# Bounds handling of the indirect gate-row gathers in the six-layer recurrent kernel

A Trainium2 kernel in raw Bass, reviewed for correctness before it was run.

## The reference

~~~python
import numpy as np
import jax
import jax.numpy as jnp
def _softmax(x, axis=-1):
    return jax.nn.softmax(x, axis=axis)
def _gelu(x):
    return jax.nn.gelu(x, approximate=True)
def _silu(x):
    return jax.nn.silu(x)
def _sigmoid(x):
    return jax.nn.sigmoid(x)
def _layernorm(x, axis=-1, eps=1e-05):
    m = jnp.mean(x, axis=axis, keepdims=True)
    v = jnp.var(x, axis=axis, keepdims=True)
    return (x - m) / jnp.sqrt(v + eps)
def _scatter_add(tgt, idx, src, axis=0):
    return tgt.at[idx].add(src)
def _segment_sum(src, seg, n):
    return jax.ops.segment_sum(src, seg, n)
kernel_name = 'mk_rec_standalone_d1_rec_r8_3430cf'
def setup_inputs(seed: int=0):
    np.random.seed(seed)
    _w = jnp.asarray
    def _rec_inputs():
        import jax
        import jax.numpy as jnp
        _rk = jax.random.key(seed)
        r_state = -0.000928989 + 1.00043 * jax.random.normal(jax.random.fold_in(_rk, 1), (1024, 256), jnp.float32)
        r_token = jax.random.randint(jax.random.fold_in(_rk, 2), (1024,), 49, 31986, jnp.int32)
        return (r_state, r_token)
    r_state, r_token = _rec_inputs()
    def _L0_rec_setup():
        import jax, jax.numpy as jnp
        import numpy as np
        VOCAB = 4000
        HIDDEN = 256
        NLAYERS = 6
        BATCH = 512
        key = jax.random.key(seed)
        k1, k2, k3, k4 = jax.random.split(key, 4)
        state = jax.random.normal(k1, (BATCH, HIDDEN), dtype=jnp.float32)
        token = jax.random.randint(k2, (BATCH,), 0, VOCAB, dtype=jnp.int32)
        ih = jax.random.normal(k3, (NLAYERS, VOCAB, HIDDEN), dtype=jnp.float32) * 0.02
        hh = jax.random.normal(k4, (NLAYERS, HIDDEN, HIDDEN), dtype=jnp.float32) * 0.02
        return {'state': state, 'token': token, 'ih': ih, 'hh': hh}
    _L0_rec_all = _L0_rec_setup()
    _L0_rec_in = {k: v for k, v in _L0_rec_all.items() if k in ('ih', 'hh')}
    del _L0_rec_all
    return {'r_state': r_state, 'r_token': r_token, 'L0_rec_ih': _L0_rec_in['ih'], 'L0_rec_hh': _L0_rec_in['hh']}
def reference(r_state, r_token, L0_rec_ih, L0_rec_hh):
    import jax
    import jax.numpy as jnp
    def _L0_rec_ref(state, token, ih, hh):
        import jax, jax.numpy as jnp
        import numpy as np
        VOCAB = 4000
        HIDDEN = 256
        NLAYERS = 6
        BATCH = 512
        n_layers = ih.shape[0]
        for i in range(n_layers):
            gate = ih[i][token]
            state = jnp.tanh(state + jnp.matmul(state, hh[i]) * gate)
        return state
    y = _L0_rec_ref(r_state, r_token, L0_rec_ih, L0_rec_hh)
    return y
_drawn_inputs = setup_inputs
def setup_inputs(seed=0):
    import zlib
    import numpy as np
    out = dict(_drawn_inputs(seed))
    spreads = {}
    factors = {'L0_rec_ih': 3.854, 'L0_rec_hh': 3.835}
    for name, (base, spread) in spreads.items():
        noise = np.random.default_rng([zlib.crc32(name.encode()), seed]).standard_normal(out[name].shape)
        drawn = base * np.exp(spread * noise) if base else spread * noise
        out[name] = jnp.asarray(drawn.astype(out[name].dtype))
    for name, factor in factors.items():
        out[name] = (out[name] * factor).astype(out[name].dtype)
    return out
~~~

## The kernel before

This version passed the check below.

~~~python
import concourse.bass as bass
from concourse import mybir
from contextlib import ExitStack
P = 128
BATCH = 1024
HIDDEN = 256
LAYERS = 6
VOCAB = 4000
KC = HIDDEN // P
QUARTERS = 4
LAST_QUARTER = QUARTERS - 1
QB = BATCH // QUARTERS
TILES = BATCH // P
TPQ = TILES // QUARTERS
PART_LAYERS = [4, 2]
PARTS = len(PART_LAYERS)
FIRST_LAYER = [sum(PART_LAYERS[:h]) for h in range(PARTS)]
STEPS = LAYERS * QUARTERS
LAST_LAYER = STEPS - QUARTERS
WARM_UP = 18
FIRST_SPLIT = QUARTERS
WEIGHTS_AFTER = {2: (0, 2), 3: (0, 6), 4: (1, 0), 5: (1, 2)}
DVE_LOW_STATE = [0, 1, 2, 3]
POOL_LOW_STATE = list(range(4, LAST_LAYER))
ORDER = [0, 1, 2, 4, 3] + list(range(5, STEPS))
AT = {n: k for k, n in enumerate(ORDER)}
GATHER_BEHIND = [5, 7, 9, 11, 13]
def recurrent_cells(nc, state_t, token, gate_rows, hh, out_t):
    f32, f32r = mybir.dt.float32, mybir.dt.float32r
    i32, u32 = mybir.dt.int32, mybir.dt.uint32
    ALU, ACT = mybir.AluOpType, mybir.ActivationFunctionType
    state_v = state_t.rearrange("(c p) (q b) -> q p c b", p=P, q=QUARTERS)
    out_v = out_t.rearrange("(c p) (q b) -> q p c b", p=P, q=QUARTERS)
    out_tile = out_t.rearrange("(c p) (t b) -> t p c b", p=P, t=TILES)
    w_v = hh.rearrange("l (c p) n -> l p c n", p=P)
    with ExitStack() as ctx:
        def sb(name, shape, dt):
            return ctx.enter_context(nc.sbuf_tensor(name, shape, dt))
        def sem(name):
            return ctx.enter_context(nc.semaphore(name))
        tok = sb("tok", [P, TILES], i32)
        tok_held = sb("tok_held", [P, TILES], f32)
        wrap = sb("wrap", [P, TILES], f32)
        row_of = sb("row_of", [P, TILES], i32)
        gate = [sb(f"gate{h}", [P, TILES, PART_LAYERS[h] * HIDDEN], f32) for h in range(PARTS)]
        w = sb("w", [P, LAYERS, KC, HIDDEN], f32)
        wr = sb("wr", [P, LAYERS, KC, 2, HIDDEN], f32r)
        s = sb("s", [P, QUARTERS, KC, QB], f32)
        sh = sb("sh", [P, QUARTERS, KC, QB], f32r)
        sl = sb("sl", [P, QUARTERS, KC, QB], f32r)
        pre = sb("pre", [P, QUARTERS, KC, QB], f32)
        gp = sb("gp", [P, QUARTERS, TPQ, HIDDEN], f32)
        ident = sb("ident", [P, P], f32)
        prod = [ctx.enter_context(nc.psum_tensor(f"prod{q}", [P, TPQ, HIDDEN], f32)) for q in range(QUARTERS)]
        turned = [ctx.enter_context(nc.psum_tensor(f"turned{q}", [P, KC, QB], f32)) for q in range(QUARTERS)]
        last_prod = [prod[LAST_QUARTER], prod[0]]
        last_turned = [turned[LAST_QUARTER], turned[0]]
        tok_in = sem("tok_in")
        state_in = [sem(f"state_in{q}") for q in range(QUARTERS)]
        w_in = [sem(f"w_in{l}") for l in range(LAYERS)]
        gate_in = [[sem(f"gate_in{h}_{t}") for t in range(TILES)] for h in range(PARTS)]
        ident_zero = sem("ident_zero")
        ident_ready = sem("ident_ready")
        index_step = sem("index_step")
        rows_ready = sem("rows_ready")
        wh_ready = sem("wh_ready")
        wl_ready = sem("wl_ready")
        sh_ready = sem("sh_ready")
        sl_dve = sem("sl_dve")
        sl_pool = sem("sl_pool")
        prod_ready = sem("prod_ready")
        gated = sem("gated")
        turn_ready = sem("turn_ready")
        pre_ready = sem("pre_ready")
        s_ready = sem("s_ready")
        out_done = sem("out_done")
        def wait_sh(eng, n):
            eng.wait_ge(sh_ready, AT[n - QUARTERS] + 1)
        def wait_sl(eng, n):
            made = n - QUARTERS
            if made in DVE_LOW_STATE:
                eng.wait_ge(sl_dve, DVE_LOW_STATE.index(made) + 1)
            else:
                eng.wait_ge(sl_pool, POOL_LOW_STATE.index(made) + 1)
        with nc.Block() as block:
            @block.sync
            def _(sp):
                def load_state(q):
                    sp.dma_start(s[:, q], state_v[q]).then_inc(state_in[q], 16)
                def load_weights(l):
                    sp.dma_start(w[:, l], w_v[l]).then_inc(w_in[l], 16)
                sp.dma_start(tok[:, :], token).then_inc(tok_in, 16)
                load_state(0)
                load_weights(0)
                load_state(1)
                sp.wait_ge(rows_ready, 1)
                load_state(2)
                load_weights(1)
                load_state(3)
                for l, (h, t) in WEIGHTS_AFTER.items():
                    sp.wait_ge(gate_in[h][t], 16)
                    load_weights(l)
                for q in range(QUARTERS - 1):
                    sp.wait_ge(s_ready, AT[LAST_LAYER + q] + 1)
                    sp.dma_start(out_v[q], s[:, q]).then_inc(out_done, 16)
                for t in range(TPQ):
                    sp.wait_ge(s_ready, STEPS + t)
                    sp.dma_start(out_tile[LAST_QUARTER * TPQ + t],
                                 s[:, LAST_QUARTER, :, t * P:(t + 1) * P]).then_inc(out_done, 16)
                sp.wait_ge(out_done, 16 * (QUARTERS - 1 + TPQ))
            @block.gpsimd
            def _(pool):
                nc.gpsimd.memset(ident[:, :], 0.0).then_inc(ident_zero, 1)
                pool.wait_ge(ident_zero, 1)
                nc.gpsimd.affine_select(out=ident[:, :], in_=ident[:, :], compare_op=ALU.not_equal, fill=1.0,
                                        base=0, pattern=[[-1, P]], channel_multiplier=1).then_inc(ident_ready, 1)
                def gather(h, t):
                    nc.gpsimd.indirect_dma_start(
                        gate[h][:, t], None, gate_rows[h],
                        bass.IndirectOffsetOnAxis(row_of[:, t:t + 1].bitcast(u32), 0),
                    ).then_inc(gate_in[h][t], 16)
                def low_state(n):
                    q = n % QUARTERS
                    pool.wait_ge(s_ready, AT[n] + 1)
                    nc.gpsimd.tensor_tensor(sl[:, q], s[:, q], sh[:, q].bitcast(f32), ALU.subtract).then_inc(sl_pool, 1)
                pool.wait_ge(rows_ready, 1)
                for t in range(TILES):
                    gather(0, t)
                for t in range(3):
                    gather(1, t)
                for n in POOL_LOW_STATE:
                    low_state(n)
                    if n in GATHER_BEHIND:
                        gather(1, 3 + GATHER_BEHIND.index(n))
            @block.scalar
            def _(act):
                def round_weights(l):
                    act.wait_ge(w_in[l], 16)
                    nc.scalar.copy(wr[:, l, :, 0], w[:, l]).then_inc(wh_ready, 1)
                def tanh(n):
                    q = n % QUARTERS
                    act.wait_ge(pre_ready, AT[n] + 1)
                    if n < LAST_LAYER:
                        nc.scalar.activation(sh[:, q], pre[:, q], ACT.Tanh).then_inc(sh_ready, 1)
                    nc.scalar.activation(s[:, q], pre[:, q], ACT.Tanh).then_inc(s_ready, 1)
                round_weights(1)
                for n in ORDER[:-1]:
                    tanh(n)
                    if n in (1, 5, 9, 13):
                        round_weights((n + 7) // QUARTERS)
                q = LAST_QUARTER
                for t in range(TPQ):
                    act.wait_ge(pre_ready, STEPS + t)
                    at = slice(t * P, (t + 1) * P)
                    nc.scalar.activation(s[:, q, :, at], pre[:, q, :, at], ACT.Tanh).then_inc(s_ready, 1)
            @block.vector
            def _(dve):
                dve.wait_ge(tok_in, 16)
                nc.vector.tensor_scalar(tok_held[:, :], tok[:, :], -float(VOCAB), float(VOCAB - 1), ALU.max, ALU.min).then_inc(index_step, 1)
                dve.wait_ge(index_step, 1)
                nc.vector.tensor_scalar(wrap[:, :], tok_held[:, :], 0.0, float(VOCAB), ALU.is_lt, ALU.mult).then_inc(index_step, 1)
                dve.wait_ge(index_step, 2)
                nc.vector.tensor_tensor(row_of[:, :], tok_held[:, :], wrap[:, :], ALU.add).then_inc(rows_ready, 1)
                def low_weights(l):
                    dve.wait_ge(wh_ready, l)
                    nc.vector.tensor_tensor(wr[:, l, :, 1], w[:, l], wr[:, l, :, 0].bitcast(f32), ALU.subtract).then_inc(wl_ready, 1)
                def low_state(n):
                    q = n % QUARTERS
                    dve.wait_ge(s_ready, AT[n] + 1)
                    nc.vector.tensor_tensor(sl[:, q], s[:, q], sh[:, q].bitcast(f32), ALU.subtract).then_inc(sl_dve, 1)
                def gates_of(n, t):
                    l, q = divmod(n, QUARTERS)
                    h = max(h for h in range(PARTS) if FIRST_LAYER[h] <= l)
                    at = (l - FIRST_LAYER[h]) * HIDDEN
                    return h, gate[h][:, q * TPQ + t[0]:q * TPQ + t[-1] + 1, at:at + HIDDEN]
                def gating(n):
                    q = n % QUARTERS
                    h, gates = gates_of(n, range(TPQ))
                    dve.wait_ge(prod_ready, AT[n] + 1)
                    for t in range(TPQ):
                        dve.wait_ge(gate_in[h][q * TPQ + t], 16)
                    nc.vector.tensor_tensor(gp[:, q], prod[q][:, :, :], gates, ALU.mult).then_inc(gated, 1)
                def sum_up(n):
                    q = n % QUARTERS
                    dve.wait_ge(turn_ready, AT[n] + 1)
                    nc.vector.tensor_tensor(pre[:, q], turned[q][:, :, :], s[:, q], ALU.add).then_inc(pre_ready, 1)
                gating(0)
                low_weights(1)
                sum_up(0)
                gating(1)
                low_state(0)
                sum_up(1)
                gating(2)
                gating(4)
                sum_up(2)
                low_state(1)
                low_weights(2)
                gating(3)
                sum_up(4)
                low_state(2)
                gating(5)
                sum_up(3)
                sum_up(5)
                low_state(3)
                gating(6)
                for n in range(7, STEPS - 1):
                    gating(n)
                    if n in (9, 13, 17):
                        low_weights((n + 3) // QUARTERS)
                    sum_up(n - 1)
                q, n = LAST_QUARTER, STEPS - 1
                for t in range(TPQ):
                    h, gates = gates_of(n, [t])
                    dve.wait_ge(prod_ready, STEPS + t)
                    nc.vector.tensor_tensor(gp[:, q, t:t + 1], last_prod[t][:, t:t + 1, :], gates, ALU.mult).then_inc(gated, 1)
                    if t == 0:
                        sum_up(n - 1)
                for t in range(TPQ):
                    at = slice(t * P, (t + 1) * P)
                    dve.wait_ge(turn_ready, STEPS + t)
                    nc.vector.tensor_tensor(pre[:, q, :, at], last_turned[t][:, :, at], s[:, q, :, at], ALU.add).then_inc(pre_ready, 1)
            @block.tensor
            def _(pe):
                def plain(n):
                    l, q = divmod(n, QUARTERS)
                    pe.wait_ge(w_in[l], 16)
                    pe.wait_ge(state_in[q], 16)
                    for t in range(TPQ):
                        for c in range(KC):
                            last = nc.tensor.matmul(prod[q][:, t, :], s[:, q, c, t * P:(t + 1) * P], w[:, l, c, :],
                                                    start=c == 0, stop=c == KC - 1)
                    last.then_inc(prod_ready, 1)
                def high(n, tiles, banks):
                    l, q = divmod(n, QUARTERS)
                    pe.wait_ge(wl_ready, l)
                    wait_sh(pe, n)
                    for half in range(2):
                        for t in tiles:
                            for c in range(KC):
                                nc.tensor.matmul(banks[t][:, t, :], sh[:, q, c, t * P:(t + 1) * P], wr[:, l, c, half],
                                                 start=half == 0 and c == 0 and t == tiles[0], stop=False,
                                                 skip_group_check=True)
                def low(n, tiles, banks):
                    l, q = divmod(n, QUARTERS)
                    wait_sl(pe, n)
                    for t in tiles:
                        for c in range(KC):
                            last = nc.tensor.matmul(banks[t][:, t, :], sl[:, q, c, t * P:(t + 1) * P], wr[:, l, c, 0],
                                                    start=False, stop=c == KC - 1, skip_group_check=True)
                    last.then_inc(prod_ready, 1)
                def turns(n, tiles, banks):
                    q = n % QUARTERS
                    for t in tiles:
                        for c in range(KC):
                            last = nc.tensor.transpose(banks[t][:, c, t * P:(t + 1) * P],
                                                       gp[:, q, t, c * P:(c + 1) * P], ident[:, :])
                    last.then_inc(turn_ready, 1)
                def turn(n):
                    pe.wait_ge(gated, AT[n] + 1)
                    turns(n, range(TPQ), [turned[n % QUARTERS]] * TPQ)
                def product(n):
                    high(n, range(TPQ), [prod[n % QUARTERS]] * TPQ)
                    low(n, range(TPQ), [prod[n % QUARTERS]] * TPQ)
                pe.wait_ge(ident_ready, 1)
                for _ in range(WARM_UP):
                    nc.tensor.transpose(turned[0][:, 0, 0:P], ident[:, :], ident[:, :])
                plain(0)
                plain(1)
                turn(0)
                plain(2)
                high(4, range(TPQ), [prod[0]] * TPQ)
                turn(1)
                low(4, range(TPQ), [prod[0]] * TPQ)
                plain(3)
                turn(2)
                turn(4)
                product(5)
                turn(3)
                high(6, range(TPQ), [prod[2]] * TPQ)
                turn(5)
                low(6, range(TPQ), [prod[2]] * TPQ)
                for n in range(7, STEPS - 1):
                    product(n)
                    turn(n - 1)
                n, q = STEPS - 1, LAST_QUARTER
                for t in range(TPQ):
                    if t == 1:
                        pe.wait_ge(gated, AT[LAST_LAYER] + 1)
                    high(n, [t], last_prod)
                    low(n, [t], last_prod)
                    if t == 0:
                        turn(n - 1)
                for t in range(TPQ):
                    pe.wait_ge(gated, STEPS + t)
                    if t == 1:
                        pe.wait_ge(pre_ready, AT[LAST_LAYER] + 1)
                    turns(n, [t], last_turned)
def kernel(r_state, r_token, L0_rec_ih, L0_rec_hh):
    import numpy as _np
    import concourse.bacc as _bacc
    from concourse import mybir as _mybir
    from concourse.bass_utils import run_bass_kernel_spmd as _run
    ih = _np.asarray(L0_rec_ih).transpose(1, 0, 2)
    arrays = {
        "state_t": _np.ascontiguousarray(_np.asarray(r_state).T),
        "token": _np.ascontiguousarray(_np.asarray(r_token).reshape(TILES, P).T),
        "hh": _np.ascontiguousarray(_np.asarray(L0_rec_hh)),
    }
    for h, l in enumerate(FIRST_LAYER):
        arrays[f"gates{h}"] = _np.ascontiguousarray(ih[:, l:l + PART_LAYERS[h]]).reshape(VOCAB, -1)
    nc = _bacc.Bacc("TRN2", target_bir_lowering=False, num_devices=1)
    dram = {n: nc.dram_tensor(f"{n}_dram", a.shape, _mybir.dt.from_np(a.dtype), kind="ExternalInput").ap() for n, a in arrays.items()}
    out_t = nc.dram_tensor("out_t_dram", (HIDDEN, BATCH), _mybir.dt.float32, kind="ExternalOutput").ap()
    recurrent_cells(nc, dram["state_t"], dram["token"], [dram[f"gates{h}"] for h in range(PARTS)], dram["hh"], out_t)
    r = _run(nc, [{f"{n}_dram": a for n, a in arrays.items()}], core_ids=[0])
    return _np.ascontiguousarray(r.results[0]["out_t_dram"].T)
~~~

## The change

The kernel runs six recurrent layers over 1024 tokens in four batch quarters, with gate rows fetched by indirect DMA from two packed tables of 4000 rows. The Vector engine first turns each token into a table row by clamping it and wrapping negative values. The change gives each gather an explicit index limit derived from `VOCAB` and selects the non-error out-of-bounds mode, so an index past the limit does not stop the program.

~~~diff
--- before.py
+++ after.py
@@ -117,8 +117,9 @@
                 def gather(h, t):
                     nc.gpsimd.indirect_dma_start(
                         gate[h][:, t], None, gate_rows[h],
                         bass.IndirectOffsetOnAxis(row_of[:, t:t + 1].bitcast(u32), 0),
+                        bounds_check=VOCAB - 2, oob_is_err=False,
                     ).then_inc(gate_in[h][t], 16)
                 def low_state(n):
                     q = n % QUARTERS
                     pool.wait_ge(s_ready, AT[n] + 1)
~~~

## The check

The check is the build for the chip, then a run in the instruction-level simulator with its race detector on. The run must end, and the outputs must be finite and agree with the reference within bounds. The ways it can end:

A. it passes
B. a data race: two accesses to the same memory (SBUF, PSUM or DRAM) that nothing orders, a PSUM bank conflict among them
C. a semaphore race: a wait that different increments can meet, or an increment or clear that is not ordered with a wait and can change what the wait sees
D. deadlock or hang: instructions wait on each other for ever, whether the build finds the cycle, the simulator stops, or the run times out
E. NaN or inf turns up in an output or on the way
F. wrong values: finite, but they differ from the reference by more than the check allows
G. a read of memory that was never written or still holds another tile's data, or an access out of bounds
H. the build refuses the kernel: no space, an operand or instruction that the hardware rules do not allow, or a check of the builder such as low-precision accumulation
I. the chip stops the program with an error

## The review, before the run

The only edit is in `gather(h, t)`: `bounds_check=VOCAB - 2, oob_is_err=False`. The first question is which indices reach it.

**Indices.** `tok_held` is `min(max(tok, -4000), 3999)`. `wrap` adds 4000 only when the held value is negative. The drawn tokens lie in [49, 31986), so `wrap` is 0 and `row_of = min(tok, 3999)`. All values are far below 2^24, so the fp32 arithmetic is exact. The legal rows are 0 to 3999, and the previous version passed with row 3999 as the clamp target.

**The limit.** `VOCAB - 2` is 3998. Read as the largest allowed index, it rejects 3999; read as an exclusive bound, it rejects 3998 as well. Either way the last row is rejected.

This is not a rare index. Tokens of 3999 or more make up (31986 − 3999) / 31937, about 87.6% of the draw. That is roughly 897 of 1024 tokens, or about 112 of the 128 partitions in each tile. With `oob_is_err=False` nothing is raised, and the expected behaviour is that those rows are not transferred.

**What the skipped rows hold.** `gate[h]` is a plain SBUF tensor. Its only writer is this gather, once per `(h, t)`, and nothing memsets it. Skipped partitions keep the simulator's fill for unwritten memory, which is NaN.

**Synchronisation does not hide or change this.**
- The Trainium skill's DMA page says a software-generated DMA has all 16 engines post their increment whatever the transfer shape. Each `gate_in[h][t]` should therefore still reach 16.
- `gating(0)` waits for `gate_in[0][0]` and `gate_in[0][1]`, then computes `gp[:, q] = prod * gates`. About 112 partitions per tile multiply by NaN.
- `turn(0)` transposes `gp`, `sum_up(0)` adds it to the state, and `tanh(0)` writes `sh` and `s`. Later layers feed these back through the matmuls, so NaN reaches the outputs.

**Checked and found safe.**
- Gather order: `pool.wait_ge(rows_ready, 1)` follows the `row_of` write, which is itself chained through `index_step` 1 and 2.
- Gather count: part 0 issues 8. Part 1 issues 3 plus 5 from `GATHER_BEHIND`, also 8. Each has its own semaphore, so no wait can be met by another gather.
- `WEIGHTS_AFTER` waits on gathers (0,2), (0,6), (1,0) and (1,2), all issued before the Pool loop, so there is no new cycle.
- Gate buffers are never reused, so no older finite row can stand in for a skipped one.
- PSUM banks, `start` flags and the `ORDER`/`AT` counting are untouched from the passing version. The eight 2 KiB tensors fill the eight banks as before.
- SBUF size, dtypes and access patterns are unchanged.
- `VOCAB - 2` is a plain integer limit, so a build refusal is unlikely.

**Least trusted place.** It is the limit against the clamp `float(VOCAB - 1)`: the two differ by one, exactly on the row most tokens use. `VOCAB - 1` would make the check inert.

**Which failure shows first.** The gather should complete quietly, and the first symptom should be NaN in `gp` or beyond. If the simulator names the unwritten read itself, the result is G. If it clips the index to 3998 or supplies zeros, the values would be finite but wrong for most tokens, which is F. Passing would require row 3999 still to be fetched.

Chances: A 3%, B 1%, C 1%, D 1%, E 66%, F 11%, G 14%, H 2%, I 1%.

Forecast: E.

## The result

The version produced NaN or inf.

~~~text
NonfiniteError: gate0 has 58624 nan elements, 89.453125%
~~~

## Why

**The fault.** Two limits on the same row number disagree by one. The Vector engine clamps tokens with `float(VOCAB - 1)`, so `row_of` runs up to 3999, the last of the `VOCAB` = 4000 rows. The changed gather passes `bounds_check=VOCAB - 2`, which is 3998. Row 3999 is legal in the table but past the gather's limit, and `oob_is_err=False` lets the transfer carry on without reporting it.

**How often it bites.** Tokens are drawn from 49 up to, but not including, 31986. All tokens of 3999 and above are held at 3999, which is 27987 of 31937 possible values, about 87.6%. The clamp makes the rejected row the most common one.

**From skipped rows to the message.** Each gather is the only writer of its `gate[h][:, t]`, and nothing fills the tensor beforehand. A row that is not transferred leaves its bytes never written, and the simulator fills such memory with NaN.

The only readers of `gate` are the gating multiplies on the Vector engine. A full `gating(n)` takes `gate[h][:, q * TPQ + t[0]:q * TPQ + t[-1] + 1, at:at + HIDDEN]`, which is 128 × 2 × 256 = 65536 elements. The message gives 58624 elements as 89.453125%, and 58624 / 0.89453125 = 65536. So the percentage was taken over one such operand.

58624 / 256 = 229, so 229 of the 256 gate rows in that operand are NaN. The clamp predicts about 224 on average, so 229 is an ordinary draw. One gather destination would be 128 × 1024 = 131072 elements and the whole of `gate0` 1048576; neither fits.

`gating(0)` is the first reader in the Vector program. If the check acts at the first bad read, the operand is quarter 0, tiles 0 and 1, layer 0. The message does not print the instruction, so this is inferred.

A gating read comes after its waits on `gate_in[h][q * TPQ + t]` for 16. The two gathers behind that operand must therefore still have raised their semaphores in full. The waits were met although most of the data had not moved.

**Repair.** No repair run is shown. The smallest change that the evidence supports is to delete the added line, which gives back the version that passed. `bounds_check=VOCAB - 1` (not run) would cure it if the limit is the largest index allowed. If the limit is exclusive, it would still reject 3999.

Filling `gate` with zeros first (not run) would only remove the NaN: most tokens would then get a zero gate, so the values would be finite but wrong. Setting `oob_is_err=True` (not run) would leave the limit wrong.

**Unrelated lines.** The `index_step` chain, `WEIGHTS_AFTER`, `GATHER_BEHIND`, the PSUM banks and the `ORDER`/`AT` counts are unchanged and play no part.

**Not settled.** The run does not show whether index 3998 is rejected too. That a rejected row is skipped, not written with something else, is inferred from the NaN count and the lack of any other NaN source.

## On a chip

Probably harmful: if the chip also skips out-of-range rows, most tokens would be multiplied by whatever bytes the `gate` tensors last held, most likely giving wrong results, and `oob_is_err=False` asks for no error. This rests on the code alone; nothing shown states what the chip does with a rejected index or what unwritten SBUF holds there.

## The review in hindsight

The review was right in letter and cause. The deciding step was to set the limit 3998 beside the clamp `float(VOCAB - 1)` and then weigh the rejected row by the drawn tokens: "This is not a rare index." Its estimate of 87.6% sits close to the 229 of 256 rows in the message. It also closed the way out through older data with "Gate buffers are never reused", and expected the semaphores to reach 16, which fits a failure at the gating read.

One small flaw: it said "the first symptom should be NaN in `gp` or beyond". The checker complained one step earlier, about the operand read from `gate0`. The review allowed that naming the unwritten read would make the result G; the tool did name `gate0`, but reported it as a nonfinite value.

## What to carry to other kernels

When an index limit is added to an indirect DMA, compare it with the largest index that the code can produce, and settle whether the limit itself is allowed. Then ask how often the edge index occurs: a clamp earlier in the kernel can make the last row the most common one. With errors turned off, check what the destination holds where a row is not transferred, because a full completion semaphore does not show that every row was written.
